# A change to a kernel

A Trainium2 kernel in raw Bass. Each change is traced through the code before it is run; then its result is given, and at the end why.

## The inputs

From the reference program:

~~~python
kernel_name = 'mk_gnn_preln_d4_gnn_r8_6fb394'
~~~

The reference program's inputs, by name, type and shape:

~~~text
x: float32 [6250, 96]
src: int32 [200000]
dst: int32 [200000]
edge_attr_32: float32 [200000, 32]
L0_gnn_W1_l: float32 [96, 96]
L0_gnn_b1: float32 [96]
L0_gnn_W1_r: float32 [96, 96]
L0_gnn_W2_l: float32 [96, 96]
L0_gnn_b2: float32 [96]
L0_gnn_W2_r: float32 [96, 96]
L1_gnn_W_self: float32 [96, 96]
L1_gnn_W_neigh: float32 [96, 96]
L1_gnn_b: float32 [96]
L2_gnn_W1_msg: float32 [96, 96]
L2_gnn_W1_edge: float32 [32, 96]
L2_gnn_W1_root: float32 [96, 96]
L2_gnn_b1: float32 [96]
L2_gnn_W2_msg: float32 [96, 96]
L2_gnn_W2_edge: float32 [32, 96]
L2_gnn_W2_root: float32 [96, 96]
L2_gnn_b2: float32 [96]
L3_gnn_W1: float32 [96, 96]
L3_gnn_b1: float32 [96]
L3_gnn_W2: float32 [96, 96]
L3_gnn_b2: float32 [96]
L3_gnn_gn1_w: float32 [96]
L3_gnn_gn1_b: float32 [96]
L3_gnn_gn1_a: float32 [96]
L3_gnn_gn2_w: float32 [96]
L3_gnn_gn2_b: float32 [96]
L3_gnn_gn2_a: float32 [96]
~~~

## The kernel

This version passes the check below. Parts that the changes do not touch are left out, as marked.

~~~python
from contextlib import ExitStack
import concourse.bass as bass
from concourse import mybir
P = 128
N, E, D, DE = 6250, 200000, 96, 32
TILES = -(-N // P)
NPAD = TILES * P
GROUP = 7
GROUPS = TILES // GROUP
HALF = 16
STEP = 2 * HALF
STEPS = -(-E // (P * STEP))
SLOTS = STEPS * STEP
TAIL = E - (P - 1) * SLOTS
MAIN, REST = 112, 15
QUAD = P // DE
BIG = 3.4028235e38
PAD_NODE = 8191
SRC_BITS = 13
WIN = 8
WINDOWS = NPAD // WIN
ROW = 32
ROWS = P * SLOTS // ROW
WIN_TILES = 3
WIN_ROWS = WIN_TILES * P // ROW
WIN_GROUP = 112
WIN_GROUPS = WINDOWS // WIN_GROUP
WIN_BLOCKS = TILES // WIN_GROUPS
QUARTER = 4
HOT_ROWS = QUARTER * WIN_TILES
CELLS = WIN * TILES
MAX_COUNT = 16.0
A_BUFS = 4
PARTS = 3
EPS = 1e-5
WEIGHTS = ["L0_gnn_W1_l", "L0_gnn_W1_r", "L0_gnn_W2_l", "L0_gnn_W2_r", "L1_gnn_W_self",
           "L1_gnn_W_neigh", "L2_gnn_W1_msg", "L2_gnn_W1_root", "L2_gnn_W2_msg",
           "L2_gnn_W2_root", "L3_gnn_W1", "L3_gnn_W2"]
BIASES = {"L0_gnn_W1_l": "L0_gnn_b1", "L0_gnn_W2_l": "L0_gnn_b2", "L1_gnn_W_self": "L1_gnn_b",
          "L2_gnn_W1_root": "L2_gnn_b1", "L2_gnn_W2_root": "L2_gnn_b2",
          "L3_gnn_W1": "L3_gnn_b1", "L3_gnn_W2": "L3_gnn_b2"}
NORMS = ["L3_gnn_gn1_w", "L3_gnn_gn1_b", "L3_gnn_gn1_a", "L3_gnn_gn2_w", "L3_gnn_gn2_b",
         "L3_gnn_gn2_a"]
STAGES = [
# ... lines 45 to 64 left out
def numbered():
    seen = {}
    for i, s in enumerate(STAGES):
        yield i, seen.get(s[0], 0), s
        seen[s[0]] = seen.get(s[0], 0) + 1
PASSES = [s for s in STAGES if s[0] == "edges"]
LOADS = 2 + len(WEIGHTS) + len(BIASES) + 2 * QUAD + len(NORMS)
class Chain:
    def __init__(self, engine, sem):
        self.engine, self.sem, self.n, self.reg, self.per = engine, sem, 0, None, 0
    def __call__(self, ins):
        self.n += 1
        ins.then_inc(self.sem, 1)
        self.engine.wait_ge(self.sem, self.n if self.reg is None else self.reg * self.per + self.n)
    def enter(self, reg, per, first=0):
        self.reg, self.per, self.at, self.first = reg, per, self.n, first
        self.n -= first * per
    def leave(self, trips):
        assert self.n == self.at + self.per - self.first * self.per
        self.n, self.reg = self.at + self.per * trips, None
def place(k):
    how = PASSES[k][2]
    return how, sum(s[2] == how for s in PASSES[:k])
def build(nc, a, out):
    f32, bf16, i32, f8 = mybir.dt.float32, mybir.dt.bfloat16, mybir.dt.int32, mybir.dt.float8e4
    ALU = mybir.AluOpType
    ACT = mybir.ActivationFunctionType
    AX = mybir.AxisListType
    with ExitStack() as ctx:
        def sb(name, shape, dt=f32):
            return ctx.enter_context(nc.sbuf_tensor(name, shape, dt))
        def sem(name):
            return ctx.enter_context(nc.semaphore(name))
        table = nc.dram_tensor("table", (NPAD, D), f32, kind="Internal").ap()
        running = nc.dram_tensor("running", (P * SLOTS, D), f32, kind="Internal").ap()
        keys = nc.dram_tensor("keys", (ROWS, ROW), i32, kind="Internal").ap()
        sample_rows = nc.dram_tensor("sample_rows", (P, SLOTS // ROW), f32, kind="Internal").ap()
        starts = nc.dram_tensor("starts", (NPAD + 1,), f32, kind="Internal").ap()
        adjacency = nc.dram_tensor("adjacency", (TILES, P, TILES * P // 2), bf16, kind="Internal").ap()
        edge_tail = nc.dram_tensor("edge_tail", (SLOTS, DE), f32, kind="Internal").ap()
        x = sb("x_sb", [P, TILES, D])
        h = sb("h_sb", [P, TILES, D])
        h2 = sb("h2_sb", [P, TILES, D])
        agg = sb("agg_sb", [P, TILES, D])
        tmp = sb("tmp_sb", [P, TILES, D])
        node_tile = {"x": x, "h": h, "h2": h2, "agg": agg, "agg2": tmp}
        src = sb("src_sb", [P, SLOTS + STEP], i32)
        dst_f = sb("dst_f", [P, SLOTS])
        keep = sb("keep", [P, SLOTS])
        idx_stage = sb("idx_stage", [P, 2, HALF], i32)
        keep_stage = sb("keep_stage", [P, 2, HALF])
        EDGE_WORDS, BLOCK_WORDS = 2 * HALF * (2 * D + DE), TILES * P // 4
        edge_and_blocks = sb("edge_and_blocks", [P, EDGE_WORDS + A_BUFS * BLOCK_WORDS])
        edge_buf = edge_and_blocks[:, 0:EDGE_WORDS]
        msg = edge_buf[:, 0:2 * HALF * D].rearrange("p (b s f) -> p b s f", b=2, f=D)
        run = edge_buf[:, 2 * HALF * D:4 * HALF * D].rearrange("p (b s f) -> p b s f", b=2, f=D)
        ea = edge_buf[:, 4 * HALF * D:].rearrange("p (b s f) -> p b s f", b=2, f=DE)
        parts = edge_buf[:, 0:TILES * PARTS * D // 2].bitcast(bf16).rearrange("p (t k f) -> p t k f", k=PARTS, f=D)
        a_buf = edge_and_blocks[:, EDGE_WORDS:].bitcast(f8).rearrange("p (a t n) -> p a t n", t=TILES, n=P)
        block_stage = (edge_and_blocks[:, EDGE_WORDS + (A_BUFS - WIN_BLOCKS) * BLOCK_WORDS:].bitcast(f8)
                       .rearrange("p (a t n) -> p a t n", t=TILES, n=P))
        part_sum = sb("part_sum", [P, 2, D])
        eaT = sb("eaT", [P, 2, HALF // QUAD, P])
        fix_row = sb("fix_row", [P, D])
        fixed = sb("fixed", [P, D])
        chainT = sb("chainT", [D, P + 1])
        ident = sb("ident", [P, P])
# ... lines 132 to 155 left out
        def inside(tile, at, shape, dt):
            n = 1
            for v in shape[1:]:
                n *= v
            size = {f32: 4, i32: 4, bf16: 2, f8: 1}[dt]
            assert at * 4 + n * size <= TILES * D * 4 and n * size % 4 == 0
            v = tile[:, :, :].rearrange("p t f -> p (t f)")[0:shape[0], at:at + n * size // 4]
            v = v if dt == f32 else v.bitcast(dt)
            names = "abcd"[:len(shape) - 1]
            if len(names) == 1:
                return v
            return v.rearrange(f"p ({' '.join(names)}) -> p {' '.join(names)}",
                               **{c: m for c, m in zip(names, shape[1:])})
# ... lines 169 to 173 left out
        near_n = inside(tmp, SLOTS, [P, TILES, P], bf16)
        samples_n = inside(x, 0, [P, TILES, SLOTS // ROW], f32)
        keys_n = inside(x, TILES * TILES, [P, TILES, ROW], i32)
        win_keys = inside(h, SLOTS, [WIN_GROUP, 2, WIN_TILES * P], i32)
        win_tmp = inside(h, SLOTS + 2 * WIN_TILES * P, [WIN_GROUP, 2, WIN_TILES * P], i32)
        decoded = inside(h, SLOTS + 4 * WIN_TILES * P, [WIN_GROUP, 2, 2, WIN_TILES * P], f32)
        colsT = inside(h2, 0, [P, 2, WINDOWS // QUARTER, WIN_TILES, QUARTER], f32)
# ... lines 181 to 193 left out
        wide = sb("wide", [P, D])
# ... lines 195 to 204 left out
        ps = ctx.enter_context(nc.psum_tensor("ps", [P, 8, 512], f32))
        ps_nodeT = [ps[0:D, 2 * i:2 * i + 2, :].rearrange("p b (t n) -> p (b t) n", n=P)[:, 0:GROUP, :]
                    for i in range(2)]
        ps_out = ps[:, 4:6, :].rearrange("p b (t n) -> p (b t) n", n=P)[:, 0:GROUP, 0:D]
        ps_outw = ps[:, 4:6, :].rearrange("p b (t n) -> p (b t) n", n=P)
        ps_eaT = [ps[:, i, :].rearrange("p (q n) -> p q n", n=P) for i in range(2)]
        ps_edge = ps[:, 2:6, 0:QUAD * D]
        ps_dec = ps[:, 0:2 * WIN_TILES, CELLS:CELLS + WIN_GROUP].rearrange("p (v k) n -> p v k n", v=2)
        ps_cells = ps[:, :, 0:CELLS].rearrange("p (b w) c -> p b w c", b=2)
        ps_rootT = ps[0:D, 6, 0:P]
        ps_root = ps[:, 7, 384:384 + D]
        ps_bad = ps[:, 7, 0:1]
        ps_firsts = ps[:, 6, 0:P]
        ps_lastT = ps[0:D, 7, 0:P]
# ... lines 219 to 231 left out
        wideT_ready = sem("wideT_ready")
        crossT_copied = sem("crossT_copied")
# ... lines 234 to 237 left out
        drained = sem("drained")
# ... lines 239 to 257 left out
        sets = {"sum": edge_set("sum", 5), "max": edge_set("max", 2)}
        ea_loaded = [sem(f"ea_loaded{i}") for i in range(2)]
        ea_turned = [sem(f"ea_turned{i}") for i in range(2)]
        eaT_ready = [sem(f"eaT_ready{i}") for i in range(2)]
        edge_ready = [sem(f"edge_ready{i}") for i in range(2)]
        edge_used = sem("edge_used")
        root_staged = sem("root_staged")
        root_turned = sem("root_turned")
        root_lhs_ready = sem("root_lhs_ready")
        root_projected = sem("root_projected")
# ... lines 268 to 296 left out
        marks = sem("marks")
        EDGE_PARTS = [(0, MAIN), (MAIN, P - 1), (P - 1, P)]
        def by_tile(v):
            return v.rearrange("(t p) f -> p t f", p=P)
# ... lines 301 to 304 left out
        LAST = TILES - 1
        LAST_N = N - LAST * P
        block = ctx.enter_context(nc.Block())
        @block.sync
        def _(sp):
            def load_edges(to, v, done):
                for p0, p1 in EDGE_PARTS:
                    part = v[p0 * SLOTS:min(p1 * SLOTS, E)]
                    w = part.shape[0] // (p1 - p0)
                    sp.dma_start(to[p0:p1, 0:w], part.rearrange("(p s) -> p s", s=w)).then_inc(done, 16)
            def store_running(r, hf, q, n):
                sp.wait_ge(q["scanned"][hf], r + STEPS * n + 2)
                sp.dma_start(running_rows[:, bass.ds(r * (STEP * D) + hf * HALF * D, HALF * D)],
                             run[:, hf, :, :].rearrange("p s f -> p (s f)")).then_inc(q["stored"][hf], 16)
            def load_attributes(r, hf):
                at = bass.ds(r * (STEP * DE) + hf * HALF * DE, HALF * DE)
                for p0, p1 in EDGE_PARTS:
                    v = a["edge_attr_32"][p0 * SLOTS:p1 * SLOTS, :] if p1 < P else edge_tail
                    sp.dma_start(ea[p0:p1, hf, :, :].rearrange("p s f -> p (s f)"),
                                 v.rearrange("(p s) f -> p (s f)", s=SLOTS)[:, at]).then_inc(ea_loaded[hf], 16)
# ... lines 325 to 342 left out
            for i, name in enumerate(WEIGHTS):
                sp.dma_start(w_all[0:D, i, :], a[name]).then_inc(loaded, 16)
                if name in BIASES:
                    sp.dma_start(w_all[D:D + 1, i, :], a[BIASES[name]].unsqueeze(0)).then_inc(loaded, 16)
            for i, name in enumerate(("L2_gnn_W1_edge", "L2_gnn_W2_edge")):
                for q in range(QUAD):
                    sp.dma_start(w_edge[q * DE:(q + 1) * DE, i, q, :], a[name]).then_inc(loaded, 16)
            for i, name in enumerate(NORMS):
                sp.dma_start(norm_p[:, i, :], a[name].unsqueeze(0).to_broadcast([P, D])).then_inc(loaded, 16)
            def store_blocks(first, end):
                with sp.Fori(first, end) as g:
                    for i in range(WIN_BLOCKS):
                        sp.wait_ge(cells_copied, g * (4 * WIN_BLOCKS) + 4 * i + 4 + 2)
                        sp.sem_inc(marks, 1)
                        sp.dma_start(adjacency[bass.ds(g * WIN_BLOCKS + i, 1), :, :].rearrange("a p n -> (a p) n"),
                                     block_stage[:, i, :, :].rearrange("p t n -> p (t n)").bitcast(bf16)
                                     ).then_inc(block_stored, 16)
                        sp.wait_ge(block_stored, g * (16 * WIN_BLOCKS) + 16 * i + 16)
                        sp.sem_inc(stage_free, 1)
            store_blocks(0, 6)
            sp.wait_ge(starts_made, 1)
            with nc.allow_non_contiguous_dma(reason="single words: one for each node"):
                sp.dma_start(starts[1:NPAD + 1].rearrange("(t p) -> p t", p=P), find_n[1][:, :]
                             ).then_inc(starts_stored, 16)
                sp.dma_start(starts[0:1].unsqueeze(0), keep[0:1, 0:1]).then_inc(starts_stored, 16)
                sp.wait_ge(starts_stored, 32)
                sp.dma_start(start_n[:, :], starts[0:NPAD].rearrange("(t p) -> p t", p=P)).then_inc(starts_loaded, 16)
# ... lines 370 to 372 left out
            for i, k, stage in numbered():
# ... lines 374 to 377 left out
                if how == "sum":
                    with sp.If(dense):
                        with sp.Fori(0, GROUPS) as r:
                            for b in range(GROUP):
                                uses = len(range(b % A_BUFS, GROUP, A_BUFS))
                                sp.wait_ge(a_used[b % A_BUFS], r * uses + uses * GROUPS * n + b // A_BUFS + 1)
                                sp.dma_start(a_buf[:, b % A_BUFS, :, :].rearrange("p t n -> p (t n)").bitcast(bf16),
                                             adjacency[bass.ds(r * GROUP + b, 1), :, :].rearrange("a p n -> (a p) n")
                                             ).then_inc(a_loaded[b % A_BUFS], 16)
                    with sp.Else():
                        sp.wait_ge(stage_done, i)
                        sp.dma_start(by_tile(table), node_tile[stage[1]][:, :, :]).then_inc(q["table_stored"], 16)
                        with sp.Fori(0, STEPS) as r:
                            for hf in range(2):
                                store_running(r, hf, q, n)
                else:
                    sp.wait_ge(stage_done, i)
                    sp.dma_start(by_tile(table), node_tile[stage[1]][:, :, :]).then_inc(q["table_stored"], 16)
                    for hf in range(2):
                        load_attributes(0, hf)
                    with sp.Fori(0, STEPS - 1) as r:
                        for hf in range(2):
                            store_running(r, hf, q, n)
                            sp.wait_ge(ea_turned[hf], r + STEPS * n + 1)
                            load_attributes(r + 1, hf)
                    for hf in range(2):
                        store_running(STEPS - 1, hf, q, n)
            sp.wait_ge(stage_done, len(STAGES))
            sp.dma_start(by_tile(out[0:LAST * P, :]), x[:, 0:LAST, :]).then_inc(out_stored, 16)
            sp.dma_start(out[LAST * P:N, :], x[0:LAST_N, LAST, :]).then_inc(out_stored, 16)
            sp.wait_ge(out_stored, 32)
        @block.gpsimd
        def _(pool):
            pool.memset(ident[:, :], 0.0).then_inc(pool_made, 1)
            pool.wait_ge(pool_made, 1)
            pool.affine_select(out=ident[:, :], in_=ident[:, :], compare_op=ALU.not_equal, fill=1.0,
                               base=0, pattern=[[-1, P]], channel_multiplier=1)
            pool.iota(iota_c[:, :], pattern=[[1, CELLS]], base=0, channel_multiplier=0)
            pool.iota(win_i[:, :], pattern=[[WIN_GROUP, WIN_GROUPS]], base=0, channel_multiplier=1)
            pool.iota(ramp[:, :, :], pattern=[[0, WIN_GROUPS], [1, WIN_ROWS]], base=0, channel_multiplier=0)
            pool.iota(node_i[:, :], pattern=[[P, TILES]], base=1, channel_multiplier=1)
            pool.iota(start_i[:, :], pattern=[[0, 1]], base=0, channel_multiplier=SLOTS).then_inc(ready, 1)
            def gather(to, frm, idx, done):
                pool.indirect_dma_start(to, None, frm, bass.IndirectOffsetOnAxis(ap=idx, axis=0)
                                        ).then_inc(done, 16)
            pool.wait_ge(keys_stored, 32)
            for i, (to, frm, idx) in enumerate(((samples_w, sample_rows, idx_w), (keys_w, keys, idx_w))):
                pool.wait_ge(find_ready, i + 1)
                for g in range(WIN_GROUPS):
                    gather(to[:, g, :], frm, idx[:, g:g + 1], found[i])
            pool.wait_ge(rows_ready, 1)
            for g in range(WIN_GROUPS):
                if g >= 2:
                    pool.wait_ge(decoded_ready, g - 1)
                for row in range(WIN_ROWS):
                    gather(win_keys[:, g % 2, row * ROW:(row + 1) * ROW], keys, rows_w[:, g, row:row + 1],
                           win_gathered[g % 2])
            for i, (to, frm) in enumerate(((samples_n, sample_rows), (keys_n, keys))):
                pool.wait_ge(find_ready, i + 3)
                for t in range(TILES):
                    gather(to[:, t, :], frm, idx_n[:, t:t + 1], found[i + 2])
            pool.wait_ge(nodes_found, 1)
            pool.dma_start(x[:, 0:LAST, :], by_tile(a["x"][0:LAST * P, :])).then_inc(x_loaded, 16)
            pool.dma_start(x[0:LAST_N, LAST, :], a["x"][LAST * P:N, :]).then_inc(x_loaded, 16)
            def edge_pass(q, n):
                with pool.Fori(0, STEPS) as r:
                    for hf in range(2):
                        pool.wait_ge(q["table_stored"], 16 * (n + 1))
                        pool.wait_ge(q["idx_ready"][hf], r + (STEPS + 1) * n + 1)
                        pool.wait_ge(q["scanned"][hf], r + STEPS * n + 1)
                        pool.sem_inc(marks, 1)
                        for s in range(HALF):
                            gather(msg[:, hf, s, :], table, idx_stage[:, hf, s:s + 1], q["gathered"][n][hf])
                for hf in range(2):
                    pool.wait_ge(q["stored"][hf], 16 * STEPS * (n + 1) + 16)
                gather(fix_row[:, :], running, first_i[:, :], q["row_gathered"])
                pool.wait_ge(q["row_fixed"], n + 1)
                pool.indirect_dma_start(running, bass.IndirectOffsetOnAxis(ap=first_i[:, :], axis=0),
                                        fixed[:, :], None).then_inc(q["row_stored"], 16)
                pool.wait_ge(q["row_stored"], 16 * (n + 1))
                for t in range(TILES):
                    gather(agg[:, t, :], running, end_i[:, t:t + 1], q["agg_gathered"][t // GROUP])
            pool.wait_ge(ok_ready, 1)
            dense = pool.value_load(ok_i[0:1, 0:1], min_val=0, max_val=1)
            for i, k, stage in numbered():
                if stage[0] != "edges":
                    continue
                how, n = place(k)
                if how == "max":
                    edge_pass(sets[how], n)
                else:
                    with pool.If(1 - dense):
                        edge_pass(sets[how], n)
        @block.scalar
        def _(act):
            for s in (lhs_ready, *eaT_ready):
                act.sem_inc(s, 1)
            act.sem_inc(cells_copied, 2)
            def copy_keys(g):
                act.wait_ge(dec_turned, g + 1)
                for v in range(2):
                    at = bass.ds(g * (WIN_GROUP // QUARTER), WIN_GROUP // QUARTER)
                    act.copy(colsT[:, v, at, :, :].rearrange("p q j w -> p j q w"),
                             ps_dec[:, v, :, :].rearrange("p j (q w) -> p j q w", w=QUARTER)
                             ).then_inc(colsT_ready, 1)
            def copy_blocks(g):
                for i in range(WIN_BLOCKS):
                    act.wait_ge(stage_free, g * WIN_BLOCKS + i + 1)
                    for c in range(4):
                        cells = ps_cells[:, c % 2, :, :]
                        act.wait_ge(cells_ready, g * (4 * WIN_BLOCKS) + 4 * i + c + 3)
                        act.activation(junk[:, c % 2, :].rearrange("p (w c) -> p w c", c=CELLS), cells, ACT.Relu,
                                       bias=neg_max[:, :],
                                       accum_out=over[:, bass.ds(g * (4 * WIN_BLOCKS) + 4 * i + c, 1)])
                        act.copy(block_stage[:, i, :, c * 32:(c + 1) * 32].rearrange("p t (w d) -> p w d t", d=WIN),
                                 cells.rearrange("p w (d t) -> p w d t", t=TILES), saturate=False
                                 ).then_inc(cells_copied, 1)
# ... lines 495 to 499 left out
            def group_root(r, before):
                act.wait_ge(std_in, r + before + 1)
                act.activation(group_var[:, :], group_var[:, :], ACT.Sqrt).then_inc(std_out, 1)
            roots = 0
            for i, k, stage in numbered():
# ... lines 505 to 515 left out
                    def stage_group(r):
                        act.wait_ge(transposed, r + GROUPS * k + 1)
                        if waits:
                            act.wait_ge(combined, r + 1)
                        for j, (name, _) in enumerate(stage[1]):
                            last = act.copy(node_stage[:, j, :, :],
                                            node_tile[name][:, bass.ds(r * GROUP, GROUP), :])
                        last.then_inc(staged, 1)
                    def copy_turned(r):
                        act.wait_ge(transposed, r + GROUPS * k + 2)
                        act.wait_ge(projected, r + GROUPS * k + 1)
                        for j in range(n):
                            last = act.copy(nodeT[0:D, j, :, :], ps_nodeT[j])
                        last.then_inc(lhs_ready, 1)
# ... lines 530 to 539 left out
                elif stage[0] == "edges" and stage[2] == "max":
                    m = place(k)[1]
                    source, _, to = stage[4]
                    with act.Fori(0, STEPS) as r:
                        act.copy(node_stage[:, 0, 0, :], node_tile[source][:, bass.ds(r, 1), :]
                                 .rearrange("p t f -> p (t f)")).then_inc(root_staged, 1)
                        for hf in range(2):
                            act.wait_ge(ea_turned[hf], r + STEPS * m + 1)
                            act.wait_ge(edge_ready[hf], r + STEPS * m + 1)
                            act.copy(eaT[:, hf, :, :], ps_eaT[hf]).then_inc(eaT_ready[hf], 1)
                            if hf == 0:
                                act.wait_ge(root_turned, r + STEPS * m + 1)
                                act.copy(nodeT[0:D, 0, 0, :], ps_rootT).then_inc(root_lhs_ready, 1)
                            else:
                                act.wait_ge(root_projected, r + STEPS * m + 1)
# ... lines 555 to 557 left out
        def _(pe):
# ... lines 559 to 563 left out
            pe.wait_ge(firsts_wide, 1)
            pe.transpose(ps_firsts, firsts[:, :], ident[:, :]).then_inc(firsts_turned, 1)
            pe.wait_ge(wide_ready, 1)
            pe.transpose(ps_lastT, wide[:, :], ident[:, :]).then_inc(wideT_ready, 1)
            def turn_keys(g):
                pe.wait_ge(decoded_ready, g + 1)
                if g:
                    pe.wait_ge(colsT_ready, 2 * g)
                    if g >= 2:
                        pe.wait_ge(cells_copied, 4 * WIN_BLOCKS * (g - 1) + 2)
                else:
                    pe.wait_ge(crossT_copied, 1)
                for v in range(2):
                    for j in range(WIN_TILES):
                        last = pe.transpose(ps_dec[:, v, j, :], decoded[:, g % 2, v, j * P:(j + 1) * P],
                                            ident[0:WIN_GROUP, 0:WIN_GROUP])
                last.then_inc(dec_turned, 1)
# ... lines 581 to 612 left out
            def mend(q, n):
                pe.wait_ge(q["scanned"][1], STEPS * (n + 1) + 1)
                pe.transpose(ps_lastT, run[:, 1, HALF - 1, :], ident[:, :]).then_inc(q["lastT_ready"], 1)
                pe.wait_ge(q["chain_ready"], n + 1)
                pe.transpose(ps_carry, chainT[:, 0:P], ident[0:D, 0:D]).then_inc(q["carry_ready"], 1)
            sums = 0
            for i, k, stage in numbered():
# ... lines 620 to 641 left out
                elif stage[0] == "edges":
# ... lines 643 to 648 left out
                    else:
                        with pe.Fori(0, STEPS) as r:
                            for hf in range(2):
                                pe.wait_ge(ea_loaded[hf], r * 48 + 48 * (STEPS * m + 1))
                                pe.wait_ge(eaT_ready[hf], r + STEPS * m + 1)
                                for g in range(HALF // QUAD):
                                    last = pe.transpose(ps_eaT[hf][:, g, :],
                                                        ea[:, hf, g * QUAD:(g + 1) * QUAD, :].rearrange("p s f -> p (s f)"),
                                                        ident[:, :])
                                last.then_inc(ea_turned[hf], 1)
                                pe.wait_ge(eaT_ready[hf], r + STEPS * m + 2)
                                pe.wait_ge(edge_used, r * 2 + 2 * STEPS * m + hf + 1)
                                for g in range(HALF // QUAD):
                                    last = pe.matmul(ps_edge[:, g, :], eaT[:, hf, g, :],
# ... lines 663 to 676 left out
        def _(dve):
            chain = Chain(dve, dve_done)
            gather_chain = {how: Chain(dve, q["steps"]) for how, q in sets.items()}
            dense_chain = Chain(dve, dense_steps)
            for s in (drained, edge_used, *sets["sum"]["scanned"], *sets["max"]["scanned"]):
                dve.sem_inc(s, 1)
            dve.sem_inc(acc_used, GROUP)
            dve.sem_inc(build_hot, 1)
            def end_stage(ins, i):
                ins.then_inc(stage_done, 1)
                dve.wait_ge(stage_done, i + 1)
            def over_tiles(v):
                return v.unsqueeze(1).to_broadcast([P, TILES, D])
# ... lines 690 to 703 left out
            def below(near, table_row, v, rows):
                shape = [near.shape[0], near.shape[1], near.shape[2]]
                chain(dve.tensor_tensor(near, table_row, v.unsqueeze(2).to_broadcast(shape), ALU.is_lt))
                chain(dve.tensor_reduce(rows, near, AX.X, ALU.add))
            def find_partition(v, near, find):
                n, g = v.shape[0], v.shape[1]
                below(near, firsts[0:n, :].unsqueeze(1).to_broadcast([n, g, P]), v, find[0][:, :])
                chain(dve.tensor_scalar(find[0][:, :], find[0][:, :], -1.0, 0.0, ALU.add, ALU.max))
            def find_row(v, rows, find, idx):
                below(rows, rows, v, find[1][:, :])
                chain(dve.tensor_scalar(find[1][:, :], find[1][:, :], -1.0, 0.0, ALU.add, ALU.max))
                chain(dve.scalar_tensor_tensor(out=find[0][:, :], in0=find[0][:, :], scalar=float(SLOTS // ROW),
                                               in1=find[1][:, :], op0=ALU.mult, op1=ALU.add))
                dve.tensor_copy(idx[:, :], find[0][:, :]).then_inc(find_ready, 1)
            def count_below(v, rows_i, near, find):
                chain(dve.tensor_scalar(rows_i, rows_i, SRC_BITS, None, ALU.logical_shift_right))
                below(near, rows_i, v, find[1][:, :])
# ... lines 721 to 748 left out
            chain(dve.tensor_tensor(first_f, start_f, first_n, ALU.add))
            chain(dve.tensor_scalar(first_f, first_f, -1.0, None, ALU.add))
            chain(dve.tensor_copy(first_i[:, :], first_f))
            dve.tensor_copy(wide[:, :], cross.to_broadcast([P, D])).then_inc(wide_ready, 1)
            dve.wait_ge(wideT_ready, 1)
            dve.tensor_copy(crossT[:, :], ps_lastT).then_inc(crossT_copied, 1)
            def decode(g):
                par = g % 2
                d, t = win_tmp[:, 0, :], win_tmp[:, 1, :]
                dve.wait_ge(win_gathered[par], 16 * WIN_ROWS * (g // 2 + 1))
                key = win_keys[:, par, :]
                chain(dve.tensor_scalar(d, key, SRC_BITS, None, ALU.logical_shift_right))
                chain(dve.tensor_scalar(t, key, 7, 63, ALU.logical_shift_right, ALU.bitwise_and))
                if g >= 2:
                    dve.wait_ge(dec_turned, g - 1)
                chain(dve.scalar_tensor_tensor(out=decoded[:, par, 0, :], in0=d, scalar=float(TILES), in1=t,
                                               op0=ALU.mult, op1=ALU.add))
                chain(dve.tensor_scalar(decoded[:, par, 0, :], decoded[:, par, 0, :], base_w[:, g:g + 1], None,
                                        ALU.add))
                chain(dve.tensor_scalar(need_w[:, g:g + 1], decoded[:, par, 0, WIN_TILES * P - 1:WIN_TILES * P],
                                        float(CELLS), None, ALU.is_lt))
                chain(dve.tensor_scalar(d, key, P - 1, None, ALU.bitwise_and))
                dve.tensor_copy(decoded[:, par, 1, :], d).then_inc(decoded_ready, 1)
                dve.wait_ge(decoded_ready, g + 1)
            def one_hot(to, v, c):
                n = to.shape[2]
                shape = [P, HOT_ROWS, n // 2, 2]
                return dve.tensor_tensor(
                    to.rearrange("p m (n t) -> p m n t", t=2),
                    iota_c[:, 0:n].rearrange("p (n t) -> p n t", t=2).unsqueeze(1).to_broadcast(shape),
                    cols[:, v, c * HOT_ROWS:(c + 1) * HOT_ROWS, :].unsqueeze(2).to_broadcast(shape), ALU.is_equal)
            decode(0)
            for g in range(WIN_GROUPS):
# ... lines 782 to 800 left out
                if g == 5:
                    dve.wait_ge(found[3], 16 * TILES)
                    count_below(v_n[:, :], keys_n, samples_n[:, :, 0:ROW], find_n)
                    dve.scalar_tensor_tensor(out=find_n[1][:, :], in0=find_n[0][:, :], scalar=float(ROW),
                                             in1=find_n[1][:, :], op0=ALU.mult, op1=ALU.add).then_inc(starts_made, 1)
                    dve.wait_ge(starts_made, 1)
                    dve.memset(x[:, LAST, :], 0.0).then_inc(nodes_found, 1)
                    chain(dve.tensor_scalar(find_n[0][:, :], find_n[1][:, :], -1.0, 0.0, ALU.add, ALU.max))
                    chain(dve.tensor_copy(end_i[:, :], find_n[0][:, :]))
            dve.wait_ge(starts_loaded, 16)
# ... lines 811 to 828 left out
            def dense_pass(n, scale):
# ... lines 830 to 844 left out
                dve.wait_ge(acc_used, TILES * (n + 1) + GROUP)
            def take_group(q, n, g, scale, step):
                dve.wait_ge(q["agg_gathered"][g], 16 * GROUP * (n + 1))
                at = (slice(None), slice(g * GROUP, (g + 1) * GROUP), slice(None))
                step(dve.tensor_tensor(agg[at], agg[at], scale[:, at[1]].unsqueeze(2).to_broadcast([P, GROUP, D]),
                                       ALU.mult))
            def edge_pass(how, n, scale):
                q, step = sets[how], gather_chain[how]
                op0, op1 = (ALU.mult, ALU.add) if how == "sum" else (ALU.min, ALU.max)
                step(dve.memset(run[:, 1, HALF - 1, :], 0.0))
                for hf in range(2):
                    dve.tensor_copy(idx_stage[:, hf, :], src[:, hf * HALF:(hf + 1) * HALF]
                                    ).then_inc(q["idx_ready"][hf], 1)
                with dve.Fori(0, STEPS) as r:
                    step.enter(r, 2 * HALF)
                    for hf in range(2):
                        step(dve.tensor_copy(keep_stage[:, hf, :], keep[:, bass.ds(r * STEP + hf * HALF, HALF)]))
                        dve.wait_ge(q["gathered"][n][hf], r * (16 * HALF) + 16 * HALF)
                        dve.tensor_copy(idx_stage[:, hf, :], src[:, bass.ds(r * STEP + STEP + hf * HALF, HALF)]
                                        ).then_inc(q["idx_ready"][hf], 1)
                        if how == "max":
                            dve.wait_ge(edge_ready[hf], r + STEPS * n + 2)
                            v = msg[:, hf, :, :].rearrange("p (g q) f -> p g (q f)", q=QUAD)
                            dve.tensor_tensor(v, v, ps_edge, ALU.add).then_inc(edge_used, 1)
                            dve.wait_ge(edge_used, r * 2 + 2 * STEPS * n + hf + 2)
                        dve.wait_ge(q["stored"][hf], r * 16 + 16 * STEPS * n + 16)
                        prev = run[:, 1 - hf, HALF - 1, :]
                        for s in range(HALF):
                            last = dve.scalar_tensor_tensor(
                                out=run[:, hf, s, :], in0=prev, scalar=keep_stage[:, hf, s:s + 1],
                                in1=msg[:, hf, s, :], op0=op0, op1=op1)
                            prev = run[:, hf, s, :]
                            if s < HALF - 1:
                                step(last)
                        last.then_inc(q["scanned"][hf], 1)
                        dve.wait_ge(q["scanned"][hf], r + STEPS * n + 2)
                    step.leave(STEPS)
                dve.wait_ge(q["lastT_ready"], n + 1)
                dve.tensor_tensor_scan(chainT[:, 1:P + 1], crossT[:, :], ps_lastT, 0.0, op0, op1
                                       ).then_inc(q["chain_ready"], 1)
                dve.wait_ge(q["carry_ready"], n + 1)
                dve.wait_ge(q["row_gathered"], 16 * (n + 1))
                dve.scalar_tensor_tensor(out=fixed[:, :], in0=ps_carry, scalar=join, in1=fix_row[:, :],
                                         op0=op0, op1=op1).then_inc(q["row_fixed"], 1)
                if how == "sum":
                    for g in range(GROUPS):
                        take_group(q, n, g, scale, step)
            def split(v, w, at):
                chain(dve.tensor_copy(parts[:, at[1], 0, :], v[at]))
                chain(dve.tensor_tensor(w[at], v[at], parts[:, at[1], 0, :], ALU.subtract))
                chain(dve.tensor_copy(parts[:, at[1], 1, :], w[at]))
                chain(dve.tensor_tensor(parts[:, at[1], 2, :], w[at], parts[:, at[1], 1, :], ALU.subtract))
            STEPS_OF = {"": 0, "norm": 7, "parts": 4, "norm parts": 11}
# ... lines 898 to 983 left out
                    def mask_pads():
                        chain(dve.tensor_scalar(tmp[:, LAST, :], tmp[:, LAST, :], valid, None, ALU.mult))
                    def sum_nodes(v):
                        dve.tensor_reduce(g_sum[:, :], v[:, :, :].rearrange("p t f -> p f t"), AX.X,
                                          ALU.add).then_inc(sum_in, 1)
# ... lines 989 to 1036 left out
_INS = ["x", "src", "dst", "edge_attr_32", "L2_gnn_W1_edge", "L2_gnn_W2_edge"] + WEIGHTS + list(BIASES.values()) + NORMS
def kernel(**inputs):
# ... lines 1039 to 1043 left out
    for name in _INS:
        v = np.ascontiguousarray(inputs[name])
        arrays[f"in_{name}"] = v
        aps[name] = nc.dram_tensor(f"in_{name}", v.shape, mybir.dt.from_np(v.dtype), kind="ExternalInput").ap()
    out = nc.dram_tensor("out", (N, D), mybir.dt.float32, kind="ExternalOutput").ap()
# ... lines 1049 to 1052 left out
~~~

## The check

Each version is built for the chip and then run in the instruction-level simulator with its race detector on. The run must end, and the outputs must be finite and agree with the reference within bounds. A version can fail by a data race, a semaphore race, a deadlock, NaN or inf, wrong values, a read of memory that it has not written, or a refusal by the build. The simulator fills memory that was never written with NaN and refuses most reads of bytes that still belong to an earlier tile.

## Change 1, to the kernel above

~~~diff
--- before.py
+++ after.py
@@ -14,6 +14,12 @@
 TAIL = E - (P - 1) * SLOTS
 MAIN, REST = 112, 15
 QUAD = P // DE
+PICK = 8
+PICKS = SLOTS // PICK
+HALF_PICKS = HALF // PICK
+PICKED = [[7, 15], [7]]
+PICK_HALVES = [2, 1]
+SPLIT = 32
 BIG = 3.4028235e38
 PAD_NODE = 8191
 SRC_BITS = 13
@@ -99,6 +105,7 @@
         running = nc.dram_tensor("running", (P * SLOTS, D), f32, kind="Internal").ap()
         keys = nc.dram_tensor("keys", (ROWS, ROW), i32, kind="Internal").ap()
         sample_rows = nc.dram_tensor("sample_rows", (P, SLOTS // ROW), f32, kind="Internal").ap()
+        picked = nc.dram_tensor("picked", (PICKS, P), mybir.dt.int16, kind="Internal").ap()
         starts = nc.dram_tensor("starts", (NPAD + 1,), f32, kind="Internal").ap()
         adjacency = nc.dram_tensor("adjacency", (TILES, P, TILES * P // 2), bf16, kind="Internal").ap()
         edge_tail = nc.dram_tensor("edge_tail", (SLOTS, DE), f32, kind="Internal").ap()
@@ -113,16 +120,21 @@
         keep = sb("keep", [P, SLOTS])
         idx_stage = sb("idx_stage", [P, 2, HALF], i32)
         keep_stage = sb("keep_stage", [P, 2, HALF])
-        EDGE_WORDS, BLOCK_WORDS = 2 * HALF * (2 * D + DE), TILES * P // 4
+        RUN_WORDS = 2 * HALF * D
+        EDGE_WORDS, BLOCK_WORDS = 2 * RUN_WORDS + 2 * HALF * DE, TILES * P // 4
         edge_and_blocks = sb("edge_and_blocks", [P, EDGE_WORDS + A_BUFS * BLOCK_WORDS])
         edge_buf = edge_and_blocks[:, 0:EDGE_WORDS]
-        msg = edge_buf[:, 0:2 * HALF * D].rearrange("p (b s f) -> p b s f", b=2, f=D)
-        run = edge_buf[:, 2 * HALF * D:4 * HALF * D].rearrange("p (b s f) -> p b s f", b=2, f=D)
-        ea = edge_buf[:, 4 * HALF * D:].rearrange("p (b s f) -> p b s f", b=2, f=DE)
+        msg = edge_buf[:, 0:RUN_WORDS].rearrange("p (b s f) -> p b s f", b=2, f=D)
+        run = edge_buf[:, RUN_WORDS:2 * RUN_WORDS].rearrange("p (b s f) -> p b s f", b=2, f=D)
+        ea = edge_buf[:, 2 * RUN_WORDS:].rearrange("p (b s f) -> p b s f", b=2, f=DE)
         parts = edge_buf[:, 0:TILES * PARTS * D // 2].bitcast(bf16).rearrange("p (t k f) -> p t k f", k=PARTS, f=D)
         a_buf = edge_and_blocks[:, EDGE_WORDS:].bitcast(f8).rearrange("p (a t n) -> p a t n", t=TILES, n=P)
         block_stage = (edge_and_blocks[:, EDGE_WORDS + (A_BUFS - WIN_BLOCKS) * BLOCK_WORDS:].bitcast(f8)
                        .rearrange("p (a t n) -> p a t n", t=TILES, n=P))
+        hot = (edge_and_blocks[:, EDGE_WORDS:].bitcast(bf16)
+               .rearrange("p (i t n) -> p i t n", i=HALF_PICKS, n=P))
+        pick_row = sb("pick_row", [P, 2, HALF_PICKS * P], mybir.dt.int16)
+        node_code = sb("node_code", [P, TILES, 2], mybir.dt.int16)
         part_sum = sb("part_sum", [P, 2, D])
         eaT = sb("eaT", [P, 2, HALF // QUAD, P])
         fix_row = sb("fix_row", [P, D])
@@ -157,7 +169,7 @@
             n = 1
             for v in shape[1:]:
                 n *= v
-            size = {f32: 4, i32: 4, bf16: 2, f8: 1}[dt]
+            size = {f32: 4, i32: 4, bf16: 2, mybir.dt.int16: 2, f8: 1}[dt]
             assert at * 4 + n * size <= TILES * D * 4 and n * size % 4 == 0
             v = tile[:, :, :].rearrange("p t f -> p (t f)")[0:shape[0], at:at + n * size // 4]
             v = v if dt == f32 else v.bitcast(dt)
@@ -174,6 +186,10 @@
         near_n = inside(tmp, SLOTS, [P, TILES, P], bf16)
         samples_n = inside(x, 0, [P, TILES, SLOTS // ROW], f32)
         keys_n = inside(x, TILES * TILES, [P, TILES, ROW], i32)
+        AFTER = TILES * (TILES + ROW)
+        picked_f = inside(x, AFTER, [P, 2, PICKS // 2], f32)
+        picked_i = inside(x, AFTER + PICKS, [PICKS // 2, 2, P], mybir.dt.int16)
+        pick_parts = [inside(tmp, 0, [P, SPLIT, PARTS, D], bf16), inside(agg, 0, [P, TILES - SPLIT, PARTS, D], bf16)]
         win_keys = inside(h, SLOTS, [WIN_GROUP, 2, WIN_TILES * P], i32)
         win_tmp = inside(h, SLOTS + 2 * WIN_TILES * P, [WIN_GROUP, 2, WIN_TILES * P], i32)
         decoded = inside(h, SLOTS + 4 * WIN_TILES * P, [WIN_GROUP, 2, 2, WIN_TILES * P], f32)
@@ -207,11 +223,13 @@
                     for i in range(2)]
         ps_out = ps[:, 4:6, :].rearrange("p b (t n) -> p (b t) n", n=P)[:, 0:GROUP, 0:D]
         ps_outw = ps[:, 4:6, :].rearrange("p b (t n) -> p (b t) n", n=P)
-        ps_eaT = [ps[:, i, :].rearrange("p (q n) -> p q n", n=P) for i in range(2)]
+        ps_eaT = ps[:, 0, :].rearrange("p (q n) -> p q n", n=P)
+        ps_pick = [ps[:, 1, 0:PARTS * D], ps[:, 6, 0:PARTS * D]]
+        ps_pickedT = ps[0:PICKS // 2, 5, 0:2 * P].rearrange("p (v n) -> p v n", n=P)
         ps_edge = ps[:, 2:6, 0:QUAD * D]
         ps_dec = ps[:, 0:2 * WIN_TILES, CELLS:CELLS + WIN_GROUP].rearrange("p (v k) n -> p v k n", v=2)
         ps_cells = ps[:, :, 0:CELLS].rearrange("p (b w) c -> p b w c", b=2)
-        ps_rootT = ps[0:D, 6, 0:P]
+        ps_rootT = ps[0:D, 7, 0:P]
         ps_root = ps[:, 7, 384:384 + D]
         ps_bad = ps[:, 7, 0:1]
         ps_firsts = ps[:, 6, 0:P]
@@ -261,6 +279,11 @@
         eaT_ready = [sem(f"eaT_ready{i}") for i in range(2)]
         edge_ready = [sem(f"edge_ready{i}") for i in range(2)]
         edge_used = sem("edge_used")
+        picked_stored = sem("picked_stored")
+        pick_loaded = [sem(f"pick_loaded{i}") for i in range(2)]
+        hot_ready = [sem(f"hot_ready{i}") for i in range(HALF_PICKS)]
+        pick_ready = [sem(f"pick_ready{i}") for i in range(HALF_PICKS)]
+        pick_read = [sem(f"pick_read{i}") for i in range(HALF_PICKS)]
         root_staged = sem("root_staged")
         root_turned = sem("root_turned")
         root_lhs_ready = sem("root_lhs_ready")
@@ -349,6 +372,12 @@
                     sp.dma_start(w_edge[q * DE:(q + 1) * DE, i, q, :], a[name]).then_inc(loaded, 16)
             for i, name in enumerate(NORMS):
                 sp.dma_start(norm_p[:, i, :], a[name].unsqueeze(0).to_broadcast([P, D])).then_inc(loaded, 16)
+            sp.wait_ge(crossT_copied, 1)
+            sp.dma_start(picked.rearrange("(v c) n -> c v n", v=2), picked_i).then_inc(picked_stored, 16)
+            def load_picks(step, hf):
+                n = HALF_PICKS * P
+                sp.dma_start(pick_row[:, hf, :], picked.rearrange("c n -> (c n)")[bass.ds(step * (2 * n) + hf * n, n)]
+                             .unsqueeze(0).to_broadcast([P, n])).then_inc(pick_loaded[hf], 16)
             def store_blocks(first, end):
                 with sp.Fori(first, end) as g:
                     for i in range(WIN_BLOCKS):
@@ -394,12 +423,17 @@
                     sp.wait_ge(stage_done, i)
                     sp.dma_start(by_tile(table), node_tile[stage[1]][:, :, :]).then_inc(q["table_stored"], 16)
                     for hf in range(2):
+                        load_picks(0, hf)
                         load_attributes(0, hf)
                     with sp.Fori(0, STEPS - 1) as r:
                         for hf in range(2):
+                            sp.wait_ge(hot_ready[0], r * 2 + (2 * STEPS + 1) * n + hf + 1)
+                            load_picks(r + 1, hf)
                             store_running(r, hf, q, n)
                             sp.wait_ge(ea_turned[hf], r + STEPS * n + 1)
                             load_attributes(r + 1, hf)
+                    sp.wait_ge(hot_ready[0], 2 * (STEPS - 1) + (2 * STEPS + 1) * n + 1)
+                    load_picks(STEPS - 1, 0)
                     for hf in range(2):
                         store_running(STEPS - 1, hf, q, n)
             sp.wait_ge(stage_done, len(STAGES))
@@ -413,6 +447,7 @@
             pool.affine_select(out=ident[:, :], in_=ident[:, :], compare_op=ALU.not_equal, fill=1.0,
                                base=0, pattern=[[-1, P]], channel_multiplier=1)
             pool.iota(iota_c[:, :], pattern=[[1, CELLS]], base=0, channel_multiplier=0)
+            pool.iota(node_code[:, :, :], pattern=[[P, TILES], [0, 2]], base=0, channel_multiplier=1)
             pool.iota(win_i[:, :], pattern=[[WIN_GROUP, WIN_GROUPS]], base=0, channel_multiplier=1)
             pool.iota(ramp[:, :, :], pattern=[[0, WIN_GROUPS], [1, WIN_ROWS]], base=0, channel_multiplier=0)
             pool.iota(node_i[:, :], pattern=[[P, TILES]], base=1, channel_multiplier=1)
@@ -439,14 +474,14 @@
             pool.wait_ge(nodes_found, 1)
             pool.dma_start(x[:, 0:LAST, :], by_tile(a["x"][0:LAST * P, :])).then_inc(x_loaded, 16)
             pool.dma_start(x[0:LAST_N, LAST, :], a["x"][LAST * P:N, :]).then_inc(x_loaded, 16)
-            def edge_pass(q, n):
+            def edge_pass(q, n, slots):
                 with pool.Fori(0, STEPS) as r:
                     for hf in range(2):
                         pool.wait_ge(q["table_stored"], 16 * (n + 1))
                         pool.wait_ge(q["idx_ready"][hf], r + (STEPS + 1) * n + 1)
                         pool.wait_ge(q["scanned"][hf], r + STEPS * n + 1)
                         pool.sem_inc(marks, 1)
-                        for s in range(HALF):
+                        for s in slots[hf]:
                             gather(msg[:, hf, s, :], table, idx_stage[:, hf, s:s + 1], q["gathered"][n][hf])
                 for hf in range(2):
                     pool.wait_ge(q["stored"][hf], 16 * STEPS * (n + 1) + 16)
@@ -464,10 +499,10 @@
                     continue
                 how, n = place(k)
                 if how == "max":
-                    edge_pass(sets[how], n)
+                    edge_pass(sets[how], n, [[s for s in range(HALF) if s not in taken] for taken in PICKED])
                 else:
                     with pool.If(1 - dense):
-                        edge_pass(sets[how], n)
+                        edge_pass(sets[how], n, [range(HALF)] * 2)
         @block.scalar
         def _(act):
             for s in (lhs_ready, *eaT_ready):
@@ -546,7 +581,7 @@
                         for hf in range(2):
                             act.wait_ge(ea_turned[hf], r + STEPS * m + 1)
                             act.wait_ge(edge_ready[hf], r + STEPS * m + 1)
-                            act.copy(eaT[:, hf, :, :], ps_eaT[hf]).then_inc(eaT_ready[hf], 1)
+                            act.copy(eaT[:, hf, :, :], ps_eaT).then_inc(eaT_ready[hf], 1)
                             if hf == 0:
                                 act.wait_ge(root_turned, r + STEPS * m + 1)
                                 act.copy(nodeT[0:D, 0, 0, :], ps_rootT).then_inc(root_lhs_ready, 1)
@@ -564,7 +599,10 @@
             pe.wait_ge(firsts_wide, 1)
             pe.transpose(ps_firsts, firsts[:, :], ident[:, :]).then_inc(firsts_turned, 1)
             pe.wait_ge(wide_ready, 1)
-            pe.transpose(ps_lastT, wide[:, :], ident[:, :]).then_inc(wideT_ready, 1)
+            pe.transpose(ps_lastT, wide[:, :], ident[:, :])
+            for v in range(2):
+                last = pe.transpose(ps_pickedT[:, v, :], picked_f[:, v, :], ident[:, :])
+            last.then_inc(wideT_ready, 1)
             def turn_keys(g):
                 pe.wait_ge(decoded_ready, g + 1)
                 if g:
@@ -652,10 +690,21 @@
                                 pe.wait_ge(ea_loaded[hf], r * 48 + 48 * (STEPS * m + 1))
                                 pe.wait_ge(eaT_ready[hf], r + STEPS * m + 1)
                                 for g in range(HALF // QUAD):
-                                    last = pe.transpose(ps_eaT[hf][:, g, :],
+                                    last = pe.transpose(ps_eaT[:, g, :],
                                                         ea[:, hf, g * QUAD:(g + 1) * QUAD, :].rearrange("p s f -> p (s f)"),
                                                         ident[:, :])
                                 last.then_inc(ea_turned[hf], 1)
+                                for p in range(len(PICKED[hf])):
+                                    uses = PICK_HALVES[p]
+                                    pe.wait_ge(hot_ready[p], r * uses + (uses * STEPS + 1) * m + hf + 1)
+                                    pe.wait_ge(pick_read[p], r * uses + uses * STEPS * m + hf + 1)
+                                    pe.sem_inc(marks, 1)
+                                    for t in range(TILES):
+                                        rows = pick_parts[t // SPLIT][:, t % SPLIT, :, :]
+                                        last = pe.matmul(ps_pick[p], hot[:, p, t, :],
+                                                         rows.rearrange("p k f -> p (k f)"),
+                                                         start=(t == 0), stop=(t == TILES - 1))
+                                    last.then_inc(pick_ready[p], 1)
                                 pe.wait_ge(eaT_ready[hf], r + STEPS * m + 2)
                                 pe.wait_ge(edge_used, r * 2 + 2 * STEPS * m + hf + 1)
                                 for g in range(HALF // QUAD):
@@ -678,7 +727,7 @@
             chain = Chain(dve, dve_done)
             gather_chain = {how: Chain(dve, q["steps"]) for how, q in sets.items()}
             dense_chain = Chain(dve, dense_steps)
-            for s in (drained, edge_used, *sets["sum"]["scanned"], *sets["max"]["scanned"]):
+            for s in (drained, edge_used, *pick_read, *sets["sum"]["scanned"], *sets["max"]["scanned"]):
                 dve.sem_inc(s, 1)
             dve.sem_inc(acc_used, GROUP)
             dve.sem_inc(build_hot, 1)
@@ -749,8 +798,10 @@
             chain(dve.tensor_tensor(first_f, start_f, first_n, ALU.add))
             chain(dve.tensor_scalar(first_f, first_f, -1.0, None, ALU.add))
             chain(dve.tensor_copy(first_i[:, :], first_f))
+            chain(dve.tensor_copy(picked_f.rearrange("p v c -> p (v c)"), src[:, PICK - 1:SLOTS:PICK]))
             dve.tensor_copy(wide[:, :], cross.to_broadcast([P, D])).then_inc(wide_ready, 1)
             dve.wait_ge(wideT_ready, 1)
+            dve.tensor_copy(picked_i, ps_pickedT)
             dve.tensor_copy(crossT[:, :], ps_lastT).then_inc(crossT_copied, 1)
             def decode(g):
                 par = g % 2
@@ -804,6 +855,7 @@
                     dve.scalar_tensor_tensor(out=find_n[1][:, :], in0=find_n[0][:, :], scalar=float(ROW),
                                              in1=find_n[1][:, :], op0=ALU.mult, op1=ALU.add).then_inc(starts_made, 1)
                     dve.wait_ge(starts_made, 1)
+                    dve.wait_ge(picked_stored, 16)
                     dve.memset(x[:, LAST, :], 0.0).then_inc(nodes_found, 1)
                     chain(dve.tensor_scalar(find_n[0][:, :], find_n[1][:, :], -1.0, 0.0, ALU.add, ALU.max))
                     chain(dve.tensor_copy(end_i[:, :], find_n[0][:, :]))
@@ -851,15 +903,49 @@
             def edge_pass(how, n, scale):
                 q, step = sets[how], gather_chain[how]
                 op0, op1 = (ALU.mult, ALU.add) if how == "sum" else (ALU.min, ALU.max)
+                slots = [HALF - len(taken) if how == "max" else HALF for taken in PICKED]
+                def make_hot(p, hf):
+                    shape = [P, TILES, P // 2, 2]
+                    dve.tensor_tensor(
+                        hot[:, p, :, :].rearrange("p t (n c) -> p t n c", c=2),
+                        pick_row[:, hf, p * P:(p + 1) * P].rearrange("p (n c) -> p n c", c=2)
+                        .unsqueeze(1).to_broadcast(shape),
+                        node_code[:, :, :].unsqueeze(2).to_broadcast(shape), ALU.is_equal).then_inc(hot_ready[p], 1)
                 step(dve.memset(run[:, 1, HALF - 1, :], 0.0))
                 for hf in range(2):
                     dve.tensor_copy(idx_stage[:, hf, :], src[:, hf * HALF:(hf + 1) * HALF]
                                     ).then_inc(q["idx_ready"][hf], 1)
+                if how == "max":
+                    dve.wait_ge(q["table_stored"], 16 * (n + 1))
+                    for v, to in ((agg[:, 0:SPLIT, :], pick_parts[0]), (agg[:, SPLIT:TILES, :], pick_parts[1])):
+                        step(dve.tensor_copy(to[:, :, 0, :], v))
+                        step(dve.tensor_tensor(v, v, to[:, :, 0, :], ALU.subtract))
+                        step(dve.tensor_copy(to[:, :, 1, :], v))
+                        step(dve.tensor_tensor(to[:, :, 2, :], v, to[:, :, 1, :], ALU.subtract))
+                    dve.wait_ge(pick_loaded[0], 16 * ((STEPS + 1) * n + 1))
+                    for p in reversed(range(HALF_PICKS)):
+                        make_hot(p, 0)
                 with dve.Fori(0, STEPS) as r:
                     step.enter(r, 2 * HALF)
                     for hf in range(2):
-                        step(dve.tensor_copy(keep_stage[:, hf, :], keep[:, bass.ds(r * STEP + hf * HALF, HALF)]))
-                        dve.wait_ge(q["gathered"][n][hf], r * (16 * HALF) + 16 * HALF)
+                        if how == "max":
+                            if hf == 0:
+                                dve.wait_ge(pick_loaded[1], r * 16 + 16 * (STEPS * n + 1))
+                            else:
+                                dve.wait_ge(pick_loaded[0], r * 16 + 16 * ((STEPS + 1) * n + 2))
+                                for p in range(1, HALF_PICKS):
+                                    make_hot(p, 0)
+                            for p in range(len(PICKED[hf])):
+                                uses = PICK_HALVES[p]
+                                dve.wait_ge(pick_ready[p], r * uses + uses * STEPS * n + hf + 1)
+                                if p == 0:
+                                    make_hot(p, 1 - hf)
+                                dve.tensor_reduce(msg[:, hf, PICKED[hf][p], :],
+                                                  ps_pick[p].rearrange("p (k f) -> p f k", k=PARTS),
+                                                  AX.X, ALU.add).then_inc(pick_read[p], 1)
+                        step(dve.tensor_copy(keep_stage[:, hf, :],
+                                             keep[:, bass.ds(r * STEP + hf * HALF, HALF)]))
+                        dve.wait_ge(q["gathered"][n][hf], r * (16 * slots[hf]) + 16 * slots[hf])
                         dve.tensor_copy(idx_stage[:, hf, :], src[:, bass.ds(r * STEP + STEP + hf * HALF, HALF)]
                                         ).then_inc(q["idx_ready"][hf], 1)
                         if how == "max":
~~~

### Trace

**Step 1. Hunks in order.**
- Constants: `PICK=8`, `PICKS=1568/8=196`, `HALF_PICKS=2`, `PICKED=[[7,15],[7]]`, `PICK_HALVES=[2,1]`, `SPLIT=32`.
- New DRAM `picked` (196,128) int16. `RUN_WORDS=3072` leaves the `msg`, `run` and `ea` offsets as they were.
- New view `hot` over the `a_buf` bytes; new tiles `pick_row` and `node_code`.
- `inside` accepts int16; `picked_f` and `picked_i` lie in `x`, `pick_parts` in `tmp` and `agg`.
- PSUM: `ps_eaT` shrinks to bank 0, `ps_pick` takes banks 1 and 6, `ps_pickedT` bank 5, and `ps_rootT` moves from bank 6 to 7.
- Nine semaphores are added.
- SP stores `picked` and loads rows. Pool adds an iota and gathers 14 and 15 slots per half. ACT copies the single `ps_eaT`. PE adds two transposes and the pick matmuls. DVE adds the split, the hots, the reduces and new gathered counts.

**Step 2. Sizes.** `hot` needs 2·49·128 = 12544 bf16; 4·1568 words hold exactly 12544. In `x`, `keys_n` ends at word 2401+1568 = 3969 = `AFTER`; `picked_f` ends at 4165 and `picked_i` (128 words) at 4293, under 4704. `pick_parts[0]` is 18432 B of 18816. `pick_parts[1]` is 9792 B, agg words 0..2447, while its source starts at word 3072. SBUF grows by 1024+196 B, which is small.

**Step 3. Is the pick table addressed correctly?** `src[:, 7:1568:8]` gives j=0..195 split as (v c) with c=98. The transposes write [98,128] for each v, and the store maps row v·98+c. `load_picks` offset 512·step+256·hf is row 4·step+2·hf, hence slots 32·step+16·hf+7 and +15. This matches `PICKED`. The f32 transpose reads 128 partitions with a 128-wide identity, and its output sits in one bank.

**Step 4. Ordering of the setup.** `picked_f` is chained before `wide_ready`. PE increments `wideT_ready` on the last transpose. The `picked_i` copy precedes the `crossT_copied` copy on the strict-FIFO DVE queue, and SP waits for that before its store. Cells and `ps_dec` use bank 5 only after `turn_keys(0)` sees `crossT_copied`. Could `x` be overwritten too early? `dve.wait_ge(picked_stored, 16)` precedes `nodes_found`, on which the pool's load of `x` waits. SP reads `picked` later behind `stage_done`, whose producer DVE already waited on `picked_stored`. Any other alias of `x` at that point lies in left-out lines.

**Step 5. Are the one-hot and split right?** hot[k,p,t,n] = (src of partition n == 128t+k). The matmul contracts k, giving row src for each output partition n, in the same layout as `by_tile(table)`. Three bf16 parts hold the fp32 value, with one nonzero term per sum, so the fp32 PSUM result is essentially the original. Codes up to 8191 are exact in fp32 compare. The split assumes the max stage's table source is `agg`; the STAGES lines are left out. It overwrites `agg` only after `table_stored`, and PE reads the parts only after `hot_ready`, behind chained copies. The 4-D operand shapes equal those of `one_hot`.

**Step 6. Counts for `hot_ready`, `pick_ready`, `pick_read`.** p=0: one initial hot plus two per step is 99 per pass; PE waits 2r+99m+hf+1, so r=0: 1, 2; r=24: 49, 50; r=48: 97, 98. p=1: one plus 49 is 50 per pass; PE waits r+50m+1. `pick_ready[0]` advances 98 per pass and `pick_ready[1]` 49, matching both DVE formulas. `pick_read` starts at 1 and follows the same rates, so each new group waits for the preceding reduce.

**Step 7. Is a hot overwritten while PE reads it?** `make_hot(0,1-hf)` follows the `pick_ready[0]` wait for the current half. `make_hot(1,0)` at hf=1 follows the `pick_ready[1]` wait made at hf=0 of the same step. Both writes come after the reading group.

**Step 8. Row loads.** `pick_loaded[1]` gets 49 loads per pass; DVE waits load r+1. `pick_loaded[0]` gets 1+48+1 = 50; at hf=1 DVE waits load r+2, up to 50 at r=48. SP reloads row 0 at `hot_ready[0]` ≥ 2r+1. Is hot 1 of that row already made? `reversed(range(HALF_PICKS))` and the p=1 loop before p=0 put it earlier on DVE, so yes. Row 1 reloads at 2r+2, after `make_hot(0,1)`. Each next load on a semaphore follows a hot that itself waited on the previous load, so no two increments overlap.

**Step 9. Does the ring of waits stall?** At DVE (r-1,1) load (r,0) needs only `hot_ready` 2r-1, scans of step r-2 and `ea_turned[1]` of step r-2, all past. At DVE (r,0) load (r,1) needs scan (r-1,0), its `ea_turned`, and hot 2r, also past. PE's picks (r,0) need hots from (r-1,1); picks (r,1) need the hot DVE makes after `pick_ready` (r,0). ACT's eaT copy is independent of the picks. After r=47 SP waits for 97, supplied at DVE (47,1). The ring advances.

**Step 10. Single `ps_eaT` bank.** PE writes (r,1) after it waited `eaT_ready[0]` ≥ r+2 for the (r,0) copy; (r+1,0) follows the like wait on `eaT_ready[1]`. The waits before the edge matmuls therefore protect the shared bank.

**Step 11. Bank 7 holding both root views.** ACT reads `ps_rootT` before `root_lhs_ready`, which gates the projection. ACT reads `ps_root` at hf=1, then increments `root_staged` in the next trip. PE's wait on it is in left-out lines, but the names give a strict handshake. The DVE's bank 7 reads occur only after the loop.

**Step 12. Same-engine reads on DVE.** The reduce writes `msg[:, hf, 7]` and the later add reads it. The Trainium skill's VectorE page warns that a same-engine read after write needs a semaphore or intervening op. The `keep_stage` copy sits between, and `step` waits on its completion, later in FIFO than the reduce. Pool writes other slots only; counts 224 and 240 per step match 14 and 15 gathers. The chain makes 16 steps per half, 32 = `2*HALF`, satisfying `leave`.

**Step 13. Sharing `hot` with `a_buf`.** Entering: DVE waits `table_stored`, after SP finished earlier block stores, and `dense_pass` ends on `acc_used`. Leaving: SP reaches later `a_buf` loads only after `store_running(48,1)` waits the last `scanned[1]`, which follows every hot write and pick. Pool's gathers into `agg` come after `stored`, hence after the last pick. The root's target tile is unseen; were it `tmp`, the parts would be damaged.

**Step 14. Legality.** PE reads bf16 SBUF pairs with 288 columns in one bank; DVE reads one PSUM input; the pool iota writes SBUF. In the max pass the PSUM page's bank rule is met for `ps_pick`: it uses banks apart from 0 and 2 to 5, and inside its own banks the `pick_ready` and `pick_read` waits order PE's writes and DVE's reads.

**Step 15. Weighing.** No fault follows from the printed lines. The riskiest new access is `hot` over `a_buf`, closed by the `pick_ready` waits inside the pass and the final `scanned` wait on SP after it. What remains is the left-out stage tuples and `x` aliases. The forecast is a pass.

Verdict before the run: it passes the check (chance of passing: 82 in 100).

### Result

The version passed the check.

## Why change 1 passed

A near version failed with a data race:

~~~text
RaceCondition: Single-core race (core 0)
WRITE(pick_row) without proper synchronization with prior op READ(pick_row) which is DVE instruction #1169, but this WRITE is only synchronized with DVE instructions through #1168. The current op is SDMA packets on HWDGE queue of SP (qSPDynamicHW) engines 0,1,2,3,4,5,6,7,8,9,10,11,12,13,14,15 (#257 on engine 0).
Prior Instruction I-9615 : DVE TensorTensor out=[dt.bfloat16@edge_and_blocks_set+20608:[[26880, 128], [1, 6272]]] in=[dt.int16@pick_row_set+128:[[512, 128], [0, 49], [1, 128]], dt.int16@node_code_set:[[98, 128], [2, 49], [0, 64], [1, 2]]] op=AluOpType.is_equal  update:S[hot_ready1]++1
[cut]
~~~

From that version to this one:

~~~diff
--- before.py
+++ after.py
@@ -924,5 +924,5 @@
                         step(dve.tensor_tensor(to[:, :, 2, :], v, to[:, :, 1, :], ALU.subtract))
                     dve.wait_ge(pick_loaded[0], 16 * ((STEPS + 1) * n + 1))
-                    for p in range(HALF_PICKS):
+                    for p in reversed(range(HALF_PICKS)):
                         make_hot(p, 0)
                 with dve.Fori(0, STEPS) as r:
~~~

`pick_row` is where it could most easily have broken. One SP load refills a whole half, and both one-hots read that half: `make_hot(0, 0)` its first 128 codes, `make_hot(1, 0)` the next 128. SP guards the first refill with `hot_ready[0]` alone: for r=0, hf=0, n=0 it waits for 1, then issues `load_picks(r + 1, hf)`.

That is sound only if the increment of `hot_ready[0]` comes after the other read. `for p in reversed(range(HALF_PICKS)):` issues p=1 first and p=0 last. DVE is strict FIFO (skill page), so the later increment covers both reads. In the loop the `range(1, HALF_PICKS)` hots precede `make_hot(p, 1 - hf)` at hf=1 in the same way.

The near version issued p=0 first. Its message names DVE #1169, reading `pick_row_set+128` and updating `hot_ready1`, which is `make_hot(1, 0)`; its output offset 20608 = 14336 + 6272 confirms p=1. The SP write was synchronized only through #1168, likely `make_hot(0, 0)`. The deciding rule, that a wait covers only instructions up to the one that increments, comes from the message; the order comes from the code. What the near version does on a chip was not run.

The trace in hindsight. The forecast was right. Step 8 decided it: it asks whether hot 1 of the row is already made and closes this with `reversed(range(HALF_PICKS))` and the loop order. Its counts 49 and 50 and the 97 of step 9 recount correctly. Step 15 ranks `hot` over `a_buf` as riskiest instead.

Step 5, "4-D operand shapes equal those of one_hot", is false: [128, 49, 64, 2] against [128, 12, n//2, 2]; the rank agrees. Step 11, "bank 7 reads occur only after the loop", holds within a pass but not for the whole kernel: the `crossT` copy reads `ps_lastT` during setup. Neither alters the outcome.

Steps 4, 5, 11 and 13 rested partly on left-out lines: `x` aliases, the max source, the root handshake and the root target. The pass settles those doubts for the simulator only.

To carry over. When one DMA refills a buffer that several instructions of one engine read, and the refill waits on the semaphore of only one of them, check in the prologue as well as in the loop that this one is issued last on that FIFO engine.
